# A change to a kernel

A Trainium2 kernel in raw Bass. Each change is traced through the code before it is run; then its result is given, and at the end why.

## The inputs

From the reference program:

~~~python
kernel_name = 'mk_gps_d1_gnn_r8_ea4e23'
~~~

The reference program's inputs, by name, type and shape:

~~~text
x: float32 [12500, 256]
src: int32 [212500]
dst: int32 [212500]
edge_weight: float32 [212500]
L0_gnn_weight: float32 [256, 256]
L0_mix_Wqkv: float32 [768, 256]
L0_mix_ln1_g: float32 [256]
L0_mix_ln1_b: float32 [256]
L0_mix_W1: float32 [256, 256]
L0_mix_b1: float32 [256]
L0_mix_W2: float32 [256, 256]
L0_mix_b2: float32 [256]
L0_mix_ln2_g: float32 [256]
L0_mix_ln2_b: float32 [256]
L0_ffn_attention_mask: float32 [8, 1, 1, 512]
L0_ffn_wr: float32 [256, 1]
L0_ffn_br: float32 [1]
L0_ffn_w1: float32 [256, 1024]
L0_ffn_b1: float32 [1024]
L0_ffn_w2: float32 [1024, 256]
L0_ffn_b2: float32 [256]
~~~

## The kernel

This version passes the check below. Parts that the changes do not touch are left out, as marked.

~~~python
import concourse.bass as bass
from concourse import mybir
from contextlib import ExitStack
import numpy as np
N, C, E, HEADS, HID, NQKV = 12500, 256, 212500, 8, 1024, 768
P = 128
CC = C // P
NT = (N + P - 1) // P
LASTROWS = N - (NT - 1) * P
KEEP = max(1, int(0.5 * N)) - 1
FP = -(-KEEP // (2 * P))
EPS_LN, EPS_ATTN = 1e-5, 1e-6
T = 13
SBE = T * P
NSB = -(-E // SBE)
EPAD = NSB * SBE
ETAIL = E - (NSB - 1) * SBE
# ... lines 18 to 20 left out
V = 6
QD = 4
NQ = NSB // QD
GS = 256
GP = GS // 2
RW = C + 2
RG = 8
NGMAX = (EPAD + NSB * NT + NT * (GS - 1)) // GS
NGROUPS = 1 + NGMAX + RG + 1
GJ = -(-NGROUPS // P)
DUMPP = NGROUPS * GP
LEAST = SBE // 2
NDUMP = NPR - LEAST
DUMPS = 4
# ... lines 35 to 41 stand in the diff
                                mybir.dt.uint32)
# ... lines 43 to 49 stand in the diff
    xnT_d = nc.dram_tensor("xn_transposed", [NT, P, C], F32).ap()
# ... lines 51 to 53 left out
    rows_d = nc.dram_tensor("sorted_rows", [2 * (DUMPP + DUMPS * NDUMP), RW], F32).ap()
    pairs_d = rows_d.rearrange("(q k) f -> q (k f)", k=2)
    gb_d = nc.dram_tensor("group_bucket", [GJ * P], I32).ap()
    with ExitStack() as ctx:
        def sb(name, shape, dt=F32):
            return ctx.enter_context(nc.sbuf_tensor(name, shape, dt))
        def sem(name):
            return ctx.enter_context(nc.semaphore(name))
# ... lines 62 to 69 left out
        ident = sb("ident", [P, P])
        ident_b = sb("ident_b", [P, P], BF16)
        before = sb("before", [P, P], BF16)
        ones_b = sb("ones_b", [P, P], BF16)
        zeros_b = sb("zeros_b", [P, 208], BF16)
        onesf = sb("onesf", [P, P])
# ... lines 76 to 80 left out
        meta = sb("meta", [P, 4], I32)
        rowbuf = sb("rowbuf", [P, 2 * S, RW])
        node = sb("node", [P, 12 * C])
# ... lines 84 to 94 left out
        firstb = sb("firstb", [P, NSB], I32)
        stats = sb("stats", [P, G, 6])
# ... lines 97 to 102 stand in the diff
        spare = sb("spare", [P, 1])
# ... lines 104 to 110 left out
        gcol = sb("gcol", [P, 1])
# ... lines 112 to 121 left out
        def half(at, n, of, dt=BF16):
            return of[:, at:at + n // 2].bitcast(dt)
        meta6 = half(0, T * V * NSB, tabs).rearrange("p (t v s) -> p t v s", t=T, v=V)
# ... lines 125 to 137 left out
        rsrc, rdst, rew, fbkt, floc, fdrel = (part(k * SBE, SBE) for k in range(6))
        browr = half(6 * SBE, SBE, acc, F16)
        at = 6 * SBE + SBE // 2
# ... lines 141 to 144 left out
        tabl = part(at, 16, NSB)
        bcmp = part(at + 16 * NSB, GJ, NT)
        at += QD * SBE
        prod_h = half(at, 2 * SBE, acc, F16).rearrange("p (k e) -> p k e", k=2)
        wmixs = part(at, 2 * CC * C)
        at += SBE
        wT = part(at, SBE)
        at += SBE
        bktA = half(at, SBE, acc).rearrange("p (t s) -> p t s", t=T)
# ... lines 154 to 157 left out
        drelT = rew
        dupA = half(3 * SBE, SBE, acc).rearrange("p (t s) -> p t s", t=T)
        dupe = half(3 * SBE + SBE // 2, SBE, acc).rearrange("p (t s) -> p t s", t=T)
        slotr, slotT = floc, fdrel
        slotI = slotT.bitcast(I32)
        si1, si2 = wT.bitcast(I32), rew.bitcast(I32)
# ... lines 164 to 171 stand in the diff
                 acc[:, 0:3 * GC // 2].bitcast(BF16).rearrange("p (t f) -> p t f", t=G)]
        gw_s = part(3456, CC, C, of=mb)
        buf = mb[:, 1792:1792 + QD * P + 1]
        tri = mb[:, 2306:2306 + P]
        onecol = half(2434, 2 * P, mb, F16)
# ... lines 177 to 193 left out
        wts, idx, place, rstd = (part(2560 + k * NT, NT, of=mb) for k in range(4))
        mv = part(2560 + 4 * NT, NT, 2, of=mb)
        scr = part(2560 + 6 * NT, 4 * NT, of=mb)
        ohb = half(2560 + 10 * NT, 4 * NT, mb).rearrange("p (k n) -> p k n", k=4)
        newt_t = part(2560 + 12 * NT, 3, NT, of=mb)
# ... lines 199 to 204 left out
        ps = ctx.enter_context(nc.psum_tensor("ps", [P, 8, 512], F32))
        HT, TRI, SLOT, TPX, SUPP = 0, 1, 2, 6, 7
# ... lines 207 to 210 left out
        (padset, src_in, dst_in, ew_in, wraw_in, iotas, consts, dstep, pstep) = (sem(n) for n in (
            "padset", "src_in", "dst_in", "ew_in", "wraw_in", "iotas", "consts", "dstep", "pstep"))
        (raw_ready, tab_mm, tab_read, viol_ready, viol_mm, flag_ready) = (sem(n) for n in (
            "raw_ready", "tab_mm", "tab_read", "viol_ready", "viol_mm", "flag_ready"))
        (browr_ready, brow_out, wmix_out, wmix_in, tabs_done) = (sem(n) for n in (
            "browr_ready", "brow_out", "wmix_out", "wmix_in", "tabs_done"))
        browb_in = [sem(f"browb_in{k}") for k in range(QD)]
        (ohT_ready, ht_mm, scan_done, pairs_ready, tri_mm, bias_ready, rts_ready, prod_made, slot_mm) = (
            sem(n) for n in ("ohT_ready", "ht_mm", "scan_done", "pairs_ready", "tri_mm", "bias_ready", "rts_ready",
                             "prod_made", "slot_mm"))
        (slotr_ready, slot_tr, slots_done, g_ready, cs_mm, d_ready, delta_mm, first_ready, first_mm) = (
            sem(n) for n in ("slotr_ready", "slot_tr", "slots_done", "g_ready", "cs_mm", "d_ready", "delta_mm",
# ... lines 223 to 231 stand in the diff
         pos_read, pos_ready, ohtA_ready, ohtB_ready, exp_mm, row_ready, meta_out, ds_out) = (sem(n) for n in (
# ... lines 233 to 235 left out
        win_in = [sem(f"win_in{k}") for k in range(2)]
        drw_out = [sem(f"drw_out{k}") for k in range(2)]
# ... lines 238 to 240 left out
        xnTb_in = [sem(f"xnTb_in{u}") for u in range(2)]
        (q_mm, kv_mm, elu_a, elu_v, kv_acc, kvb_ready) = (sem(n) for n in (
            "q_mm", "kv_mm", "elu_parts", "elu_done", "kv_acc", "kvb_ready"))
        q_out = [sem(f"q_out{k}") for k in range(2)]
        (qT_in, xnb_in, x_in, t_mm, x1_ready, x1T_mm, x1T_ready, h_mm, h_ready, y_mm, mix_done) = (sem(n) for n in (
# ... lines 246 to 262 stand in the diff
        xc_in = [sem(f"xc_in{s}") for s in range(2)]
        base_in = [sem(f"base_in{s}") for s in range(2)]
        EXP0, ROW0, LEFT0, MIX0 = PC, 2, 2, 1
        ELUA0, ELUV0, KVACC0, QOUT0 = 10, 6, 2, 16
        XNT0, SUP0, SPL0, RTS0, SLOT0, HT0 = 2, 2, 2, QD, 2, 2
# ... lines 268 to 271 left out
        NA = NT // 2
# ... lines 273 to 283 stand in the diff
                    step(h, k, att=2 * h + k)
            h = NA // 2
# ... lines 286 to 301 left out
            for h in range(NSB // 2 - 2, NSB // 2):
                for k in range(2):
                    step(h, k)
        xr = tiles_of(x[0:(NT - 1) * P, :])
# ... lines 306 to 311 stand in the diff
            def raw_load(a, d, landed):
                full = d[0:(NSB - 1) * SBE].rearrange("(s e) -> s e", e=SBE)
                sp.dma_start(a[0:112, :], full[0:112, :]).then_inc(landed, 16)
                sp.dma_start(a[112:NSB - 1, :], full[112:NSB - 1, :]).then_inc(landed, 16)
                sp.dma_start(a[NSB - 1:NSB, 0:ETAIL], row(d[(NSB - 1) * SBE:E])).then_inc(landed, 16)
            for k, (a, n) in enumerate(((wqkv, 6), (w1, 2), (w2, 2))):
                at = (0, 6, 8)[k]
# ... lines 319 to 342 left out
            sp.wait_ge(tab_read, 6)
            sp.dma_start(wmix_d[:, :], wmixs).then_inc(wmix_out, 16)
            sp.wait_ge(brow_out, 16)
            def browb_load(j, k, first=False):
                if not first:
# ... lines 348 to 357 stand in the diff
            def head_step(i, more):
                for s in range(2):
# ... lines 360 to 369 stand in the diff
                head_step(i, x_load)
            head_step(NG // 2 - 2, lambda s, g: x_load_last(s) if s else x_load(s, g))
            head_step(NG // 2 - 1, None)
            for j in range(2 * NG + 1, NQ):
# ... lines 374 to 380 stand in the diff
                sp.dma_start(win[:, k, :], sup_d[ds(first, P), :]).then_inc(win_in[k], 16)
# ... lines 382 to 400 left out
            def step(h, k, att=None, last_att=False, mix=None, front=False, back=False):
                i = 2 * h + k
                static = isinstance(i, int)
                if not static or i + 1 < NSB:
                    sp.wait_ge(exp_mm, EXP0 + PC * i)
                    window(i + 1, 1 - k)
                more = mix is not None and front and not (static and mix == NA - 1)
                if att is not None and not last_att:
                    sp.wait_ge(kv_mm, 2 * att + 1)
                    att_load(0, 2 * att + 2)
                if more:
                    sp.wait_ge(t_mm, mix + 1)
                    qT_load(mix + 1)
                if not static or i + 2 < NSB:
                    rows_in_window(i + 2, k, h + 2)
# ... lines 416 to 429 stand in the diff
                    qT_load(0)
                    xnb_load(0)
                    sp.dma_start(wmix, wmix_d[:, :]).then_inc(wmix_in, 16)
                if more:
                    sp.wait_ge(xnb_read, 2 * mix + 2)
                    xnb_load(mix + 1)
                if mix is not None and front:
                    sp.wait_ge(mix_done, MIX0 + mix)
                    x_back(mix, static and mix == NA - 1)
            sp.wait_ge(tabs_done, 1)
# ... lines 440 to 447 stand in the diff
            for i in range(2):
# ... lines 449 to 500 left out
        def _(pool):
            g = nc.gpsimd
            chain = Chain(pool, pstep)
            g_link = chain.link
# ... lines 505 to 513 left out
            g.memset(onesf[:, :], 1.0).then_inc(iotas, 1)
            g.memset(maskc[:, :], 1.0).then_inc(iotas, 1)
# ... lines 516 to 545 stand in the diff
                    hi, mid, lo = (sup_g[s][:, t, k * C:(k + 1) * C] for k in range(3))
                    r = r1t[:, n % 2, :]
                    pool.wait_ge(sup_ready, SUP0 + tile + 1)
                    g_link(g.tensor_tensor(r, r, hi, ALU.subtract))
# ... lines 550 to 566 stand in the diff
                pool.wait_ge(pos_ready, i + 1)
                pool.wait_ge(meta_out, i + 1)
                pool.wait_ge(ds_out, i + 1)
                pool.sem_inc(passed, 1)
                with pool.If(wide > 0):
                    g.tensor_tensor(dsg[:, :], dslot[:, k, :], firstb[:, ds(i, 1)].to_broadcast([P, S]),
                                    ALU.add).then_inc(dsg_ready, 1)
                    pool.wait_ge(dsg_ready, i + 1)
                    pool.wait_ge(row_ready, ROW0 + PC * (i + 1))
                    pool.sem_inc(passed, 1)
                    for s in range(S):
                        r = rowbuf[:, S * k + s, 0:C]
                        g.indirect_dma_start(g3[:, :], None, sup_d,
                                             bass.IndirectOffsetOnAxis(dsg[:, s:s + 1].bitcast(U32), 0)).then_inc(gath, 16)
                        pool.wait_ge(gath, 16 * (S * i + s + 1))
                        pool.sem_inc(passed, 1)
                        g.tensor_tensor(r, g3[:, 0:C], g3[:, C:2 * C], ALU.add).then_inc(gadd, 1)
                        pool.wait_ge(gadd, 2 * (S * i + s) + 1)
                        pool.sem_inc(passed, 1)
                        g.tensor_tensor(r, r, g3[:, 2 * C:3 * C], ALU.add).then_inc(gadd, 1)
                        pool.wait_ge(gadd, 2 * (S * i + s) + 2)
                        pool.sem_inc(passed, 1)
                for c in range(PC):
                    pool.wait_ge(row_ready, ROW0 + PC * i + c + 1)
                    pool.sem_inc(passed, 1)
                    g.indirect_dma_start(pairs_d, bass.IndirectOffsetOnAxis(posu[:, PC * k + c:PC * k + c + 1], 0),
                                         rowbuf[:, S * k + 2 * c:S * k + 2 * c + 2, :].rearrange("p a b -> p (a b)"),
                                         None).then_inc(scat[k], 16)
                    if c == 2 and not first:
                        pool.wait_ge(scat[1 - k], 16 * PC * (h + k))
# ... lines 597 to 603 stand in the diff
            pool.wait_ge(gb_in, 16)
            g.iota(bits[:, :, :], [[2, 16], [0, 6]], base=0, channel_multiplier=0).then_inc(bits_ready, 1)
            pool.wait_ge(mix_done, MIX0 + NA)
            steps = pool.value_load(meta[0:1, 1:2], min_val=1, max_val=NGMAX // RG + 1)
            with pool.Fori(0, steps) as i:
                for k in range(KB):
                    for h in range(2):
                        group = RG * i + 2 * k + h
                        at = pool.value_load(gb_row[0:1, ds(group + 1, 1)], min_val=0, max_val=(NT - 1) * C)
# ... lines 613 to 655 left out
        def _(pe):
# ... lines 657 to 709 left out
            def bases(j):
# ... lines 711 to 762 stand in the diff
                    last = tp(ps[:, SLOT + q, r * P:(r + 1) * P], slotr[:, (4 * q + r) * P:(4 * q + r + 1) * P], ident[:, :])
                last.then_inc(slot_tr, 1)
            pe.wait_ge(d_ready, 1)
            mm(ps[:, TRI, 0:NSB], tabl[:, 2, :], tabl[:, 3, :], start=True, stop=True).then_inc(delta_mm, 1)
# ... lines 767 to 909 left out
            with pe.Fori(0, steps) as i:
                for k in range(KB):
                    pe.wait_ge(r_in[k], 16 * (i + 1))
                    pe.wait_ge(sums_ready, KB * i + k + 1)
                    for h in range(2):
                        grp = RG * i + 2 * k + h
                        for t in range(2):
                            pe.wait_ge(ohw_ready, 2 * grp + t + 1)
# ... lines 918 to 920 left out
                        last.then_inc(grp_mm, 1)
# ... lines 922 to 934 stand in the diff
                pe.wait_ge(xc_in[s], 16 * (turn + 1))
                pe.wait_ge(x3T_ready, i + 1)
# ... lines 937 to 972 left out
        def _(act):
            A = nc.scalar.activation
# ... lines 975 to 988 left out
            tables = ((bktA,), (meta6[:, :, 3, :],), (t3(wT), meta6[:, :, 0, :]), (t3(drelT), meta6[:, :, 4, :]))
            for k, outs in enumerate(tables):
                for q in range(4):
                    job, n = 6 + 4 * k + q, min(4, T - 4 * q)
                    act.wait_ge(tab_mm, job + 1)
                    for o in outs:
# ... lines 995 to 1013 stand in the diff
                for k in range(QD):
                    A(rts[:, par, k, :], buf[:, k * P:(k + 1) * P], ACT.Identity,
# ... lines 1016 to 1033 stand in the diff
                act.wait_ge(drel_ready, i + 1)
                A(wl[:, k, :, 1], ps[:, PRM, 0:S * V].rearrange("p (s v) -> p s v", v=V)[:, :, 3],
                  ACT.Copy).then_inc(loc_ready, 1)
# ... lines 1037 to 1043 left out
            def elu_parts(n, u):
# ... lines 1045 to 1052 left out
                A(vext[:, u, :, 0:P], ps[:, KVPS + u, C:2 * C].rearrange("p (c f) -> p c f", c=CC), ACT.Copy,
                  scale=maskc[:, ds(n, 1)]).then_inc(elu_a, 1)
            def step(h, k, att=None, last_att=False, mix=None, front=False, back=False):
                i = 2 * h + k
                more = not isinstance(i, int) or i + 2 < NSB
                act.wait_ge(rows_left, i + 1)
                act.wait_ge(loc_ready, i + 1)
                act.wait_ge(w_ready, i + 1)
                act.wait_ge(drel_ready, i + 1)
                A(rowbuf[:, S * k:S * (k + 1), C:RW], wl[:, k, :, 0:2], ACT.Copy).then_inc(meta_out, 1)
                A(dslot[:, k, :], wl[:, k, :, 2], ACT.Copy).then_inc(ds_out, 1)
                if more:
                    act.wait_ge(meta_out, i + 1)
                    place_of(i + 2, k)
                if back:
                    act.wait_ge(h_mm, mix)
                    for m in range(CC):
                        A(hT[:, m, :], ps[:, HPS, m * C:(m + 1) * C], ACT.Gelu,
                          bias=b1_c[:, m:m + 1]).then_inc(h_ready, 1)
                evict(i, k, 0)
                evict(i, k, 1)
                if att is not None:
                    elu_parts(2 * att, 0)
                if more:
                    act.wait_ge(drw_out[k], 16 * (h + 1))
                    rows_of(i + 2, k)
                evict(i, k, 2)
                evict(i, k, 3)
                if att is not None:
                    elu_parts(2 * att + 1, 1)
                for c in range(4, PC):
                    evict(i, k, c)
                if mix is not None and front:
                    act.wait_ge(x1T_mm, mix + 1)
                    A(x1T.rearrange("p c r -> p (c r)"), ps[:, XTPS, :], ACT.Copy).then_inc(x1T_ready, 1)
                if mix is not None and not back:
                    A(spare[:, :], one[:, :], ACT.Gelu).then_inc(passed, 1)
# ... lines 1090 to 1127 left out
            act.wait_ge(fy_mm, FP - 2)
            hidden(FP - 1, 0)
        @block.vector
        def _(dve):
# ... lines 1132 to 1148 stand in the diff
            v.tensor_scalar(ident_h, cols[:, :], lane[:, 0:1], None, ALU.is_equal).then_inc(consts, 1)
            v.tensor_scalar(before[:, :], cols[:, :], lane[:, 0:1], None, ALU.is_gt).then_inc(consts, 1)
            v.tensor_scalar(tri, cols[:, :], lane[:, 0:1], None, ALU.is_gt).then_inc(consts, 1)
            v.tensor_scalar(maskc[:, NT - 1:NT], lane[:, 0:1], float(LASTROWS), None, ALU.is_lt).then_inc(consts, 1)
# ... lines 1153 to 1226 left out
            def quad(j, par, more=True):
                if more:
                    bucket_rows(j + 1, 1 - par, 0)
                quad_bases(j)
                if more:
                    for k in range(1, QD):
                        bucket_rows(j + 1, 1 - par, k)
                quad_slots(j, par)
                if more:
                    quad_counts(j + 1)
            dve.wait_ge(wmix_out, 16)
# ... lines 1238 to 1246 stand in the diff
                        chain.inc(v.bn_stats(stats[:, t, :], x_g[s][:, t, :]))
                    chain.wait()
                    dve.sem_inc(passed, 1)
# ... lines 1250 to 1260 stand in the diff
            for j in range(2 * NG, NQ):
                quad(j, j % 2, more=j + 1 < NQ)
            incl, before_b, tot, runs, xm, dlt, d1, d2 = (tabl[:, k, :] for k in (1, 0, 4, 5, 6, 7, 3, 8))
# ... lines 1264 to 1281 left out
            dve.wait_ge(cs_mm, 1)
            v_link(v.tensor_copy(cs, ps[:, HT, 0:NT]))
# ... lines 1284 to 1289 stand in the diff
            v.sem_inc(meta_ready, 1)
            v_link(v.tensor_scalar(pbc[:, :], ps[:, HT, P:P + 1], float(GP), float(GP), ALU.mult, ALU.add))
# ... lines 1292 to 1369 left out
            def norm_stats(a, src2):
                for u in range(2):
                    chain.inc(v.bn_stats(stats[:, a + u, :], src2[:, u, :]))
                chain.wait()
                dve.sem_inc(passed, 1)
                for u in range(2):
# ... lines 1376 to 1383 stand in the diff
                den = ps[:, TPS:TPS + 2, 0:CC * (P + 4)].rearrange("p u (c f) -> p u c f", c=CC)
# ... lines 1385 to 1387 left out
                chain.wait()
# ... lines 1389 to 1412 left out
            def second_norm(m):
# ... lines 1414 to 1416 left out
                chain.wait()
# ... lines 1418 to 1420 left out
                chain.wait()
# ... lines 1422 to 1428 stand in the diff
                left = NSB if not static else NSB - i
# ... lines 1430 to 1495 left out
            with dve.Fori(0, NG // 2) as i:
                chain.enter(i, 2 * (2 * G + 1))
                for s in range(2):
# ... lines 1499 to 1504 left out
                    chain.wait()
                    dve.sem_inc(passed, 1)
                    for t in range(G):
                        chain.inc(v.bn_aggr(mvs[:, t, :], stats[:, t, :]))
                    chain.wait()
# ... lines 1510 to 1517 stand in the diff
            v_link(v.tensor_tensor(wts[:, :], wts[:, :], rstd[:, :], ALU.mult))
# ... lines 1519 to 1522 left out
            wm, pen = scr[:, 0:NT], scr[:, NT:2 * NT]
# ... lines 1524 to 1549 left out
            chain.leave(16)
# ... lines 1551 to 1558 stand in the diff
                a, b_, d = scr[:, NT:2 * NT], scr[:, 2 * NT:3 * NT], 1
# ... lines 1560 to 1571 left out
            v_link(v.tensor_tensor(a, a, eqm, ALU.mult))
            v_link(v.tensor_tensor(a, a, gt, ALU.add))
# ... lines 1574 to 1583 stand in the diff
            v_link(v.tensor_tensor(place[:, :], a, b_, ALU.add))
            with dve.Fori(0, NG // 2) as i:
                for s in range(2):
                    n = 2 * i + s
                    dve.wait_ge(sel_left, n + 1)
# ... lines 1589 to 1623 left out
        self.eng, self.sem, self.n, self.i = eng, sem, 0, None
    def inc(self, ins):
        ins.then_inc(self.sem, 1)
        self.n += 1
    def enter(self, i, per):
        self.before, self.n, self.i, self.per = self.n, 0, i, per
# ... lines 1630 to 1632 left out
    def wait(self):
        at = self.n if self.i is None else self.before + self.i * self.per + self.n
        self.eng.wait_ge(self.sem, at)
# ... lines 1636 to 1656 left out
~~~

## The check

Each version is built for the chip and then run in the instruction-level simulator with its race detector on. The run must end, and the outputs must be finite and agree with the reference within bounds. A version can fail by a data race, a semaphore race, a deadlock, NaN or inf, wrong values, a read of memory that it has not written, or a refusal by the build. The simulator fills memory that was never written with NaN and refuses most reads of bytes that still belong to an earlier tile. The race detector takes semaphore waits and drains, with what follows from them, as order. Queue order serves between TensorE's matmuls and transposes, except in the row-tile case below; on another engine it does not order a compute instruction's write after an earlier compute instruction's read, whatever the distance. It also counts as data races, when nothing orders them, two engines on one PSUM bank and 32-partition quadrant, reads included; two matmuls from different row tiles of one tiling mode into one bank and quadrant; and two Pool instructions in which different Q7 cores both read or both write the same 16 partitions, the cores being counted from each operand's start partition. A wait on an engine's compute instruction covers its earlier compute instructions. Most reads of SBUF or PSUM bytes last written under another tensor's name are refused, padding included.

## Change 1, to the kernel above

~~~diff
--- before.py
+++ after.py
@@ -35,7 +35,8 @@
 KB, BT = 4, 4
 G = 7
 NG = NT // G
-CLEARS = (0, 39, 63, NT + RG - 1)
+CLEARS = NT + RG - 1
+MIDSB = NSB // 2
 def gps_layer_kernel(nc, x, src, dst, edge_weight, gnn_w, wqkv, ln1_g, ln1_b, w1, b1, w2, b2,
                      ln2_g, ln2_b, wr, br, fw1, fb1, fw2, fb2, out):
     F32, BF16, F16, I32, U32 = (mybir.dt.float32, mybir.dt.bfloat16, mybir.dt.float16, mybir.dt.int32,
@@ -43,7 +44,7 @@
     ALU, ACT, AX = mybir.AluOpType, mybir.ActivationFunctionType, mybir.AxisListType
     ds = bass.ds
     SIGN = -2147483648
-    NEWTON = 2 + 3 * 3
+    NEWTON = 3 + 3 * 3
     brow_d = nc.dram_tensor("bucket_rows", [NSB, SBE], F16).ap()
     drel_d = nc.dram_tensor("slot_rows_in_window", [NSB, S * P], BF16).ap()
     xn_d = nc.dram_tensor("xn_rows", [NT * P, C], F32).ap()
@@ -97,6 +98,7 @@
         mvs = sb("mvs", [P, G, 2])
         newt = sb("newt", [P, 3, 8])
         rs = sb("rs", [P, G])
+        nb = sb("nb", [P, G])
         rz = sb("rz", [P, 2 * HEADS])
         tk = sb("tk", [P, 8])
         tki = tk[:, :].bitcast(I32)
@@ -164,8 +166,9 @@
         x_g = [part(0, G, C, of=node), part(0, G, C, of=mb)]
         r1t = part(G * C, 2, C, of=node)
         zrow = part(G * C + 2 * C, 2 * RW, of=node)
-        pf_row = node[0:1, 2820:2820 + NT + RG - 1].bitcast(I32)
-        gb_pj = node[:, 2940:2940 + GJ].bitcast(I32)
+        pf_row = node[0:1, 2820:2820 + CLEARS].bitcast(I32)
+        pf_late = node[0:1, 2926:2926 + CLEARS].bitcast(I32)
+        gb_pj = node[:, 3032:3032 + GJ].bitcast(I32)
         rowflat = rowbuf[:, :, :].rearrange("p a b -> p (a b)")
         xnT_g = [rowflat[:, s * GC:(s + 1) * GC].rearrange("p (t c) -> p t c", t=G) for s in range(2)]
         sup_g = [rowflat[:, 2 * GC:2 * GC + 3 * GC // 2].bitcast(BF16).rearrange("p (t f) -> p t f", t=G),
@@ -223,9 +226,10 @@
                              "first_ready", "first_mm"))
         (meta_ready, gb_ready, gb_out, gb_in, del_ready) = (sem(n) for n in (
             "meta_ready", "gb_ready", "gb_out", "gb_in", "del_ready"))
-        cleared = [sem(f"cleared{k}") for k in range(3)]
+        cleared, cleared_first, clear_ok = sem("cleared"), sem("cleared_first"), sem("clear_ok")
         xg_in = [sem(f"xg_in{s}") for s in range(2)]
         xg_out = [sem(f"xg_out{s}") for s in range(2)]
+        xn_out = [sem(f"xn_out{s}") for s in range(2)]
         (xn_ready, tr_mm, xnT_ready, sup_mm, sup_ready, rest_ready, spl_done) = (sem(n) for n in (
             "xn_ready", "tr_mm", "xnT_ready", "sup_mm", "sup_ready", "rest_ready", "spl_done"))
         (ohs_ready, rhs_ready, perm_mm, w_ready, drel_ready, loc_ready, drelT_mm, drw_ready, g_made, pos_mm,
@@ -246,17 +250,18 @@
             "qT_in", "xnb_in", "x_in", "t_mm", "x1_ready", "x1T_mm", "x1T_ready", "h_mm", "h_ready", "y_mm",
             "mix_done"))
         fw_in, w_in, w2_in, t_read, xnb_read = (sem(n) for n in ("fw_in", "w_in", "w2_in", "t_read", "xnb_read"))
-        rows_left = sem("rows_left")
+        stage_free = sem("stage_free")
+        rows_left, norm_ready = sem("rows_left"), sem("norm_ready")
         passed, bits_ready = sem("passed"), sem("bits_ready")
         r_in = [sem(f"rows_in{k}") for k in range(KB)]
-        (ohw_ready, grp_mm, acc_done, cnt_ready, cnt_mm, final_cnt, final_mm) = (sem(n) for n in (
-            "ohw_ready", "grp_mm", "acc_done", "cnt_ready", "cnt_mm", "final_cnt", "final_mm"))
-        (x3_ready, x3T_mm, x3T_ready, fh_mm, fh_ready, fy_mm, o_ready) = (sem(n) for n in (
-            "x3_ready", "x3T_mm", "x3T_ready", "fh_mm", "fh_ready", "fy_mm", "o_ready"))
+        (ohw_ready, grp_mm, acc_done, cnt_ready, cnt_mm) = (sem(n) for n in (
+            "ohw_ready", "grp_mm", "acc_done", "cnt_ready", "cnt_mm"))
+        (x3T_mm, x3T_ready, fh_mm, fh_ready, fy_mm, o_ready) = (sem(n) for n in (
+            "x3T_mm", "x3T_ready", "fh_mm", "fh_ready", "fy_mm", "o_ready"))
         sums_ready = sem("sums_ready")
-        (rows_ready, base_out, base_free, take_ready, take_mm, sel_ready, sel_left, idu_ready,
+        (rows_ready, base_out, base_free, sel_ready, sel_left, idu_ready,
          fo_out, fo_free) = (sem(n) for n in (
-             "rows_ready", "base_out", "base_free", "take_ready", "take_mm", "sel_ready", "sel_left",
+             "rows_ready", "base_out", "base_free", "sel_ready", "sel_left",
              "idu_ready", "fo_out", "fo_free"))
         prod_ready, prod_read = sem("prod_ready"), sem("prod_read")
         sel_out = [sem(f"sel_out{s}") for s in range(2)]
@@ -273,11 +278,9 @@
         block = ctx.enter_context(nc.Block())
         tiles_of = lambda d: d.rearrange("(t p) c -> t p c", p=P)
         lanes = lambda d: d.rearrange("t p c -> p t c")
-        def clear(eng, part_):
-            with eng.Fori(CLEARS[part_], CLEARS[part_ + 1]) as i:
-                at = eng.value_load(pf_row[0:1, ds(i, 1)], min_val=0, max_val=(NGROUPS - 1) * GS)
-                eng.dma_start(rows_d[ds(at, GS), :].rearrange("(p k) f -> p (k f)", p=P),
-                              zrow[:, :]).then_inc(cleared[part_], 16)
+        def clear(eng, table, i, done):
+            at = eng.value_load(table[0:1, ds(i, 1)], min_val=0, max_val=2 * DUMPP)
+            eng.dma_start(rows_d[ds(at, GS), :].rearrange("(p k) f -> p (k f)", p=P), zrow[:, :]).then_inc(done, 16)
         def blocks_of_main(eng, step, chain=None, mixed=0):
             with eng.Fori(0, NA // 2) as h:
                 for k in range(2):
@@ -306,6 +309,8 @@
         @block.sync
         def _(sp):
             sp.sem_inc(base_free, BASE0)
+            sp.sem_inc(stage_free, 1)
+            sp.sem_inc(xg_out[1], 32)
             for k in range(2):
                 sp.sem_inc(q_out[k], QOUT0)
             row = lambda d: d.rearrange("(a b) -> a b", a=1)
@@ -348,10 +353,15 @@
                     sp.wait_ge(ohT_ready, QD * (j - 1) + k + 1)
                 sp.dma_start(browb[:, k, :], brow_d[ds(QD * j + k, 1), :].to_broadcast([P, SBE])).then_inc(
                     browb_in[k], 16)
-            def stage_out(s, g):
+            def stage_out(s, g, i, more):
+                sp.wait_ge(xg_out[1 - s], 32 * (i + 1))
+                sp.sem_inc(stage_free, 1)
                 sp.wait_ge(xn_ready, G * (g + 1))
-                sp.dma_start(lanes(tiles_of(xn_d)[ds(g * G, G)]), x_g[s]).then_inc(xg_out[s], 16)
+                sp.dma_start(lanes(tiles_of(xn_d)[ds(g * G, G)]), x_g[s]).then_inc(xn_out[s], 16)
                 sp.wait_ge(xnT_ready, XNT0 + G * (g + 1))
+                if more:
+                    sp.wait_ge(xn_out[s], 16 * (i + 1))
+                    more(s, g + 2)
                 sp.dma_start(lanes(xnT_d[ds(g * G, G)]), xnT_g[s]).then_inc(xg_out[s], 16)
                 sp.wait_ge(spl_done, SPL0 + G * (g + 1))
                 sp.dma_start(lanes(tiles_of(sup_d[0:NT * P])[ds(g * G, G)]), sup_g[s]).then_inc(xg_out[s], 16)
@@ -360,10 +370,7 @@
                     for j in (1, 2):
                         for k in range(QD):
                             browb_load(4 * i + 2 * s + j, k)
-                    stage_out(s, 2 * i + s)
-                    if more:
-                        sp.wait_ge(xg_out[s], 48 * (i + 1))
-                        more(s, 2 * i + 2 + s)
+                    stage_out(s, 2 * i + s, i, more)
             for k in range(QD):
                 browb_load(0, k, first=True)
             with sp.Fori(0, NG // 2 - 2) as i:
@@ -374,7 +381,8 @@
                 for k in range(QD):
                     browb_load(j, k)
             for s in range(2):
-                sp.wait_ge(xg_out[s], 48 * (NG // 2))
+                sp.wait_ge(xg_out[s], 32 * (s + NG // 2))
+                sp.wait_ge(xn_out[s], 16 * (NG // 2))
             sp.wait_ge(first_ready, 2)
             def window(i, k):
                 first = sp.value_load(firstb[0:1, ds(i, 1)], min_val=0, max_val=N - 1)
@@ -416,14 +424,16 @@
                     sp.wait_ge(ohtB_ready, i + 1)
                     rows_read(i + 2, k)
                 if att is not None:
+                    for c in range(2 if not last_att else CLEARS - 1 - 4 * (NA // 2)):
+                        clear(sp, pf_late, 2 * att + c + 1, cleared)
                     if not last_att:
                         sp.wait_ge(kv_mm, 2 * att + 2)
                         att_load(1, 2 * att + 3)
                     sp.wait_ge(elu_v, ELUV0 + 6 * att + 5)
                     sp.dma_start(lanes(qT_d[ds(2 * att, 2)]), qTb[k]).then_inc(q_out[k], 16)
                 if last_att:
-                    for kk_ in range(3):
-                        sp.wait_ge(cleared[kk_], 16 * (CLEARS[kk_ + 1] - CLEARS[kk_]))
+                    sp.wait_ge(cleared, 16 * (CLEARS - 1))
+                    sp.sem_inc(clear_ok, 1)
                     for kk_ in range(2):
                         sp.wait_ge(q_out[kk_], QOUT0 + 16 * (NA - NA // 2 - kk_))
                     sp.wait_ge(kv_mm, NT)
@@ -440,8 +450,12 @@
             window(0, 0)
             for u in range(2):
                 att_load(u, u)
-            sp.wait_ge(meta_ready, 1)
-            clear(sp, 0)
+            sp.wait_ge(flag_ready, 2)
+            early = sp.value_load(meta[0:1, 3:4], min_val=1, max_val=CLEARS)
+            with sp.Fori(0, early) as i:
+                clear(sp, pf_row, i, cleared_first)
+            sp.wait_ge(cleared_first, 16 * early)
+            sp.sem_inc(clear_ok, 1)
             sp.wait_ge(gb_ready, 1)
             sp.dma_start(gb_d.rearrange("(j p) -> p j", p=P), gb_pj,
                          allow_slow_non_contiguous=True).then_inc(gb_out, 16)
@@ -516,30 +530,10 @@
             g.memset(kvb[:, :, :], 0.0).then_inc(iotas, 1)
             g.iota(qiota, [[1, NPR]], base=0, channel_multiplier=0,
                    allow_small_or_imprecise_dtypes=True).then_inc(iotas, 1)
-            pool.wait_ge(tab_mm, 6 + 4)
-            pool.wait_ge(browr_ready, 1)
-            g.memset(dupA, 0.0).then_inc(padset, 1)
-            pool.wait_ge(padset, 5)
             pool.wait_ge(tab_read, TAB)
             pool.wait_ge(ew_in, 48)
-            def tables(at, n):
-                q = ds(at, n)
-                w_, r_ = wT.rearrange("p (t s) -> p t s", t=T)[:, :, q], drelT.rearrange("p (t s) -> p t s", t=T)[:, :, q]
-                chain.inc(g.tensor_tensor(w_, w_, meta6[:, :, 0, q], ALU.subtract))
-                chain.inc(g.tensor_tensor(meta6[:, :, 5, q], r_, meta6[:, :, 4, q], ALU.subtract))
-                chain.wait()
-                pool.sem_inc(passed, 1)
-                g_link(g.tensor_copy(meta6[:, :, 1, q], w_))
-                chain.inc(g.tensor_tensor(meta6[:, :, 2, q], w_, meta6[:, :, 1, q], ALU.subtract))
-                for d in range(1, T):
-                    same = dupe[:, d:T, 0:n]
-                    g_link(g.tensor_tensor(same, bktA[:, d:T, q], bktA[:, 0:T - d, q], ALU.subtract))
-                    pool.sem_inc(passed, 1)
-                    g_link(g.tensor_scalar(same, same, 0.0, None, ALU.is_equal))
-                    g_link(g.tensor_tensor(dupA[:, d:T, q], dupA[:, d:T, q], same, ALU.add))
-            TABN = 16
             with pool.Fori(0, NG // 2) as i:
-                chain.enter(i, 2 * G * 2 + 4 + 3 * (T - 1))
+                chain.enter(i, 2 * G * 2)
                 for n in range(2 * G):
                     s, t = n // G, n % G
                     tile = 2 * G * i + n
@@ -550,17 +544,18 @@
                     pool.sem_inc(passed, 1)
                     g_link(g.tensor_copy(mid, r))
                     g.tensor_tensor(lo, r, mid, ALU.subtract).then_inc(spl_done, 1)
-                tables(TABN * i, TABN)
             chain.leave(NG // 2)
-            tables(TABN * (NG // 2), NSB - TABN * (NG // 2))
+            w_, r_ = (a.rearrange("p (t s) -> p t s", t=T) for a in (wT, drelT))
+            chain.inc(g.tensor_tensor(w_, w_, meta6[:, :, 0, :], ALU.subtract))
+            chain.inc(g.tensor_tensor(meta6[:, :, 5, :], r_, meta6[:, :, 4, :], ALU.subtract))
             chain.wait()
+            g_link(g.tensor_copy(meta6[:, :, 1, :], w_))
+            g_link(g.tensor_tensor(meta6[:, :, 2, :], w_, meta6[:, :, 1, :], ALU.subtract))
             pool.sem_inc(rest_ready, 1)
             pool.wait_ge(meta_ready, 1)
-            clear(pool, 2)
-            for k in range(3):
-                pool.wait_ge(cleared[k], 16 * (CLEARS[k + 1] - CLEARS[k]))
-            pool.wait_ge(flag_ready, 1)
+            pool.wait_ge(flag_ready, 2)
             pool.wait_ge(first_ready, 2)
+            pool.wait_ge(clear_ok, 1)
             wide = pool.value_load(meta[0:1, 2:3], min_val=0, max_val=NSB)
             def step(h, k, first=False):
                 i = 2 * h + k
@@ -597,7 +592,11 @@
                         pool.sem_inc(rows_left, 1)
             step(0, 0, first=True)
             step(0, 1)
-            with pool.Fori(1, NSB // 2) as h:
+            with pool.Fori(1, MIDSB // 2) as h:
+                for k in range(2):
+                    step(h, k)
+            pool.wait_ge(clear_ok, 2)
+            with pool.Fori(MIDSB // 2, NSB // 2) as h:
                 for k in range(2):
                     step(h, k)
             pool.sem_inc(acc_done, ACC0)
@@ -711,52 +710,54 @@
                 pe.wait_ge(pairs_ready, j + 1)
                 pe.wait_ge(bias_ready, j)
                 mm(ps[:, TRI, 0:QD], tri, small[:, 2, :], start=True, stop=True).then_inc(tri_mm, 1)
-            def slots(j):
-                for k in range(QD):
-                    pe.wait_ge(prod_made, 2 * QD + QD * j + k + 1)
-                    pe.sem_inc(passed, 1)
-                    for b in range(4):
-                        last = mm(ps[:, SLOT + b, 0:416], onecol[:, ds(P - 1 - (QD * j + k), P)],
-                                  prod_h[:, k % 2, 416 * b:416 * (b + 1)], start=False, stop=False)
-                    last.then_inc(slot_mm, 1)
-            def quad(j, par, more=True):
+            def slots(j, k):
+                pe.wait_ge(prod_made, 2 * QD + QD * j + k + 1)
+                pe.sem_inc(passed, 1)
+                for b in range(4):
+                    last = mm(ps[:, SLOT + b, 0:416], onecol[:, ds(P - 1 - (QD * j + k), P)],
+                              prod_h[:, k % 2, 416 * b:416 * (b + 1)], start=False, stop=False)
+                last.then_inc(slot_mm, 1)
+            def xn_transpose(i, s, t):
+                n = 2 * G * i + G * s + t
+                pe.wait_ge(xn_ready, n + 1)
+                pe.wait_ge(xnT_ready, XNT0 + n)
+                for c in range(CC):
+                    last = tp(ps[:, TPX, c * P:(c + 1) * P], x_g[s][:, t, c * P:(c + 1) * P], ident[:, :])
+                last.then_inc(tr_mm, 1)
+            def support(i, s, t):
+                n = 2 * G * i + G * s + t
+                if t + 1 < G:
+                    xn_transpose(i, s, t + 1)
+                pe.wait_ge(xnT_ready, XNT0 + n + 1)
+                pe.wait_ge(sup_ready, SUP0 + n)
+                for c in range(CC):
+                    last = mm(ps[:, SUPP, 0:C], xnT_g[s][:, t, c * P:(c + 1) * P], gw_s[:, c, :],
+                              start=c == 0, stop=c == CC - 1)
+                last.then_inc(sup_mm, 1)
+            def quad(j, par, more=True, tile=lambda k: None):
                 if more:
                     heads(j + 1, 1 - par)
-                slots(j)
+                for k in range(QD):
+                    slots(j, k)
+                    tile(k)
                 if more:
                     bases(j + 1)
-            def support(i, s):
-                first = 2 * G * i + G * s
-                for t in range(G + 1):
-                    if t < G:
-                        n = first + t
-                        pe.wait_ge(xn_ready, n + 1)
-                        pe.wait_ge(xnT_ready, XNT0 + n)
-                        for c in range(CC):
-                            last = tp(ps[:, TPX, c * P:(c + 1) * P], x_g[s][:, t, c * P:(c + 1) * P], ident[:, :])
-                        last.then_inc(tr_mm, 1)
-                    if t > 0:
-                        n = first + t - 1
-                        pe.wait_ge(xnT_ready, XNT0 + n + 1)
-                        pe.wait_ge(sup_ready, SUP0 + n)
-                        for c in range(CC):
-                            last = mm(ps[:, SUPP, 0:C], xnT_g[s][:, t - 1, c * P:(c + 1) * P], gw_s[:, c, :],
-                                      start=c == 0, stop=c == CC - 1)
-                        last.then_inc(sup_mm, 1)
             pe.wait_ge(w_in, 16 * 10)
             heads(0, 0)
             bases(0)
             with pe.Fori(0, NG // 2) as i:
                 for s in range(2):
-                    support(i, s)
-                    for j in range(2):
-                        quad(4 * i + 2 * s + j, j)
+                    xn_transpose(i, s, 0)
+                    quad(4 * i + 2 * s, 0, tile=lambda k: support(i, s, k))
+                    quad(4 * i + 2 * s + 1, 1, tile=lambda k: support(i, s, QD + k) if QD + k < G else None)
             for j in range(2 * NG, NQ):
                 quad(j, j % 2, more=j + 1 < NQ)
             slot_bounds(False, True).then_inc(slot_mm, 1)
             pe.wait_ge(g_ready, 2)
             mm(ps[:, HT, 0:NT], tabl[:, 0, :], tabl[:, 1, 0:NT], start=True, stop=True)
             mm(ps[:, HT, P:P + 1], tri, gcol[:, :], start=True, stop=True).then_inc(cs_mm, 1)
+            pe.wait_ge(g_ready, 3)
+            mm(ps[0:1, HT, P + 1:P + 2], tabl[:, 13, 0:1], onesf[:, 0:1], start=True, stop=True).then_inc(cs_mm, 1)
             pe.wait_ge(slotr_ready, 4)
             for q in range(4):
                 for r in range(min(4, T - 4 * q)):
@@ -922,13 +923,13 @@
             with pe.Fori(0, 16) as i:
                 pe.wait_ge(cnt_ready, i + 1)
                 mm(ps[:, 0, 0:3], ones_b[:, :], cntb[:, :], start=True, stop=True).then_inc(cnt_mm, 1)
-            pe.wait_ge(final_cnt, 1)
+            pe.wait_ge(cnt_ready, 17)
             mm(ps[:, 0, 0:NT], ones_b[:, :], ohb[:, 0, 0:NT], start=True, stop=True)
             mm(ps[:, 1, 0:NT], ones_b[:, :], ohb[:, 1, 0:NT], start=True, stop=True)
-            mm(ps[:, 2, 0:NT], before[:, :], ohb[:, 1, 0:NT], start=True, stop=True).then_inc(final_mm, 1)
-            pe.wait_ge(take_ready, 1)
+            mm(ps[:, 2, 0:NT], before[:, :], ohb[:, 1, 0:NT], start=True, stop=True).then_inc(cnt_mm, 1)
+            pe.wait_ge(cnt_ready, 18)
             mm(ps[:, 3, 0:NT], ones_b[:, :], ohb[:, 2, 0:NT], start=True, stop=True)
-            mm(ps[:, 3, NT:2 * NT], before[:, :], ohb[:, 2, 0:NT], start=True, stop=True).then_inc(take_mm, 1)
+            mm(ps[:, 3, NT:2 * NT], before[:, :], ohb[:, 2, 0:NT], start=True, stop=True).then_inc(cnt_mm, 1)
             pe.wait_ge(fw_in, 32)
             pe.wait_ge(sel_ready, G + 3)
             def served_transpose(i, s, turn):
@@ -995,19 +996,24 @@
                         last = A(o[:, 4 * q:4 * q + n, :],
                                  ps[:, job % 8, 0:n * P].rearrange("p (t s) -> p t s", t=n), ACT.Copy)
                     last.then_inc(tab_read, 1)
-            def support(i, s):
-                first = 2 * G * i + G * s
-                for t in range(G + 1):
-                    if t < G:
-                        n = first + t
-                        act.wait_ge(tr_mm, n + 1)
-                        A(xnT_g[s][:, t, :], ps[:, TPX, 0:C], ACT.Copy).then_inc(xnT_ready, 1)
-                    if t > 0:
-                        n, u = first + t - 1, (s * G + t - 1) % 2
-                        act.wait_ge(sup_mm, n + 1)
-                        act.wait_ge(spl_done, n + 1)
-                        A(r1t[:, u, :], ps[:, SUPP, 0:C], ACT.Copy)
-                        A(sup_g[s][:, t - 1, 0:C], ps[:, SUPP, 0:C], ACT.Copy).then_inc(sup_ready, 1)
+            def normalise(i, s):
+                act.wait_ge(norm_ready, 2 * i + s + 1)
+                for t in range(G):
+                    A(x_g[s][:, t, :], x_g[s][:, t, :], ACT.Identity, scale=rs[:, t:t + 1],
+                      bias=nb[:, t:t + 1]).then_inc(xn_ready, 1)
+            def xnT_tile(i, s, t):
+                act.wait_ge(tr_mm, 2 * G * i + G * s + t + 1)
+                if t == 0:
+                    act.wait_ge(stage_free, 2 * i + s + 1)
+                A(xnT_g[s][:, t, :], ps[:, TPX, 0:C], ACT.Copy).then_inc(xnT_ready, 1)
+            def support(i, s, t):
+                n = 2 * G * i + G * s + t
+                if t + 1 < G:
+                    xnT_tile(i, s, t + 1)
+                act.wait_ge(sup_mm, n + 1)
+                act.wait_ge(spl_done, n + 1)
+                A(r1t[:, (s * G + t) % 2, :], ps[:, SUPP, 0:C], ACT.Copy)
+                A(sup_g[s][:, t, 0:C], ps[:, SUPP, 0:C], ACT.Copy).then_inc(sup_ready, 1)
             def ranks(j, par):
                 act.wait_ge(bias_ready, j + 1)
                 act.wait_ge(prod_made, QD * (j + 1))
@@ -1016,18 +1022,19 @@
                       bias=small[:, 3, k:k + 1]).then_inc(rts_ready, 1)
             with act.Fori(0, NG // 2) as i:
                 for s in range(2):
-                    support(i, s)
-                    for j in range(2):
+                    normalise(i, s)
+                    xnT_tile(i, s, 0)
+                    for j, tiles in enumerate(((0, 1, 2, 3), (4, 5, 6))):
                         ranks(4 * i + 2 * s + j, j)
+                        for t in tiles:
+                            support(i, s, t)
             for j in range(2 * NG, NQ):
                 ranks(j, j % 2)
             act.wait_ge(slot_mm, SLOT0 + NSB + 1)
             for b in range(4):
                 A(slotr[:, 416 * b:416 * (b + 1)], ps[:, SLOT + b, 0:416], ACT.Copy).then_inc(slotr_ready, 1)
-            act.wait_ge(meta_ready, 1)
-            clear(act, 1)
             for s in range(2):
-                act.wait_ge(xg_out[s], 48 * (NG // 2))
+                act.wait_ge(xg_out[s], 32 * (s + NG // 2))
             act.wait_ge(consts, 7)
             def place_of(i, k):
                 act.wait_ge(w_ready, i + 1)
@@ -1132,17 +1139,14 @@
             v = nc.vector
             chain = Chain(dve, dstep)
             v_link = chain.link
-            def newton(var, y, t):
-                v_link(v.tensor_scalar(t.bitcast(I32), var.bitcast(I32), 1, None, ALU.logical_shift_right))
+            def inv_sqrt(var, y, t, w):
+                v_link(v.tensor_scalar(w, var, EPS_LN, None, ALU.add))
+                v_link(v.tensor_scalar(t.bitcast(I32), w.bitcast(I32), 1, None, ALU.logical_shift_right))
                 v_link(v.tensor_scalar(y.bitcast(I32), t.bitcast(I32), -1.0, 1597463007.0, ALU.mult, ALU.add))
                 for _ in range(3):
                     v_link(v.scalar_tensor_tensor(t, y, -0.5, y, ALU.mult, ALU.mult))
-                    v_link(v.tensor_tensor(t, t, var, ALU.mult))
+                    v_link(v.tensor_tensor(t, t, w, ALU.mult))
                     v_link(v.scalar_tensor_tensor(y, t, 1.5, y, ALU.add, ALU.mult))
-            pad = slice(ETAIL, SBE)
-            v.memset(rsrc[96:P, pad].bitcast(I32), NT * P - 1).then_inc(padset, 1)
-            v.memset(rdst[96:P, pad].bitcast(I32), 0).then_inc(padset, 1)
-            v.memset(rew[96:P, pad], 0.0).then_inc(padset, 1)
             dve.wait_ge(iotas, 8)
             v.tensor_scalar(ident[:, :], cols[:, :], lane[:, 0:1], None, ALU.is_equal).then_inc(consts, 1)
             v.tensor_scalar(ident_b[:, :], cols[:, :], lane[:, 0:1], None, ALU.is_equal).then_inc(consts, 1)
@@ -1238,9 +1242,16 @@
             dve.wait_ge(tab_mm, 6)
             for k in range(QD):
                 bucket_rows(0, 0, k)
+            dve.wait_ge(tab_read, 6 + 4)
+            dve.wait_ge(tab_mm, 6 + 4)
+            v_link(v.memset(dupA, 0.0))
+            for d in range(1, T):
+                same = dupe[:, d:T, :]
+                v_link(v.tensor_tensor(same, bktA[:, d:T, :], bktA[:, 0:T - d, :], ALU.is_equal))
+                v_link(v.tensor_tensor(dupA[:, d:T, :], dupA[:, d:T, :], same, ALU.add))
             quad_counts(0)
             with dve.Fori(0, NG // 2) as i:
-                chain.enter(i, 2 * (2 * G + 1 + NEWTON + 4))
+                chain.enter(i, 2 * (2 * G + NEWTON + 4))
                 for s in range(2):
                     dve.wait_ge(xg_in[s], 32 * (i + 1))
                     for t in range(G):
@@ -1250,11 +1261,9 @@
                     for t in range(G):
                         chain.inc(v.bn_aggr(mvs[:, t, :], stats[:, t, :]))
                     chain.wait()
-                    v_link(v.tensor_scalar(newt[:, 1, 0:G], mvs[:, :, 1], EPS_LN, None, ALU.add))
-                    newton(newt[:, 1, 0:G], rs[:, :], newt[:, 0, 0:G])
-                    for t in range(G):
-                        v.tensor_scalar(x_g[s][:, t, :], x_g[s][:, t, :], mvs[:, t, 0:1], rs[:, t:t + 1],
-                                        ALU.subtract, ALU.mult).then_inc(xn_ready, 1)
+                    inv_sqrt(mvs[:, :, 1], rs[:, :], newt[:, 0, 0:G], newt[:, 1, 0:G])
+                    v.scalar_tensor_tensor(nb[:, :], mvs[:, :, 0], -1.0, rs[:, :], ALU.mult,
+                                           ALU.mult).then_inc(norm_ready, 1)
                     for j in range(2):
                         quad(4 * i + 2 * s + j, j)
             chain.leave(NG // 2)
@@ -1284,6 +1293,18 @@
             v_link(v.tensor_scalar(tk[:, 3:4], cs[:, NT - 1:NT], float(GS), float(GS), ALU.mult, ALU.add))
             v_link(v.tensor_scalar(pf_row[:, 0:NT], cs[0:1, :], float(GS), None, ALU.mult))
             v_link(v.tensor_scalar(pf_row[:, NT:], cols[0:1, 0:RG - 1], float(GS), tk[0:1, 3:4], ALU.mult, ALU.add))
+            lastg, early_b = tabl[:, 13, 1:2], tabl[:, 13, 0:1]
+            v_link(v.tensor_scalar(lastg, gcol[:, :], float(GP), float(-GP), ALU.mult, ALU.add))
+            v_link(v.tensor_tensor(lastg, runs[:, MIDSB - 1:MIDSB], lastg, ALU.is_gt))
+            v_link(v.tensor_scalar(early_b, runs[:, MIDSB - 1:MIDSB], 0.0, None, ALU.is_gt))
+            v.tensor_tensor(early_b, early_b, lastg, ALU.mult).then_inc(g_ready, 1)
+            dve.wait_ge(cs_mm, 2)
+            v_link(v.tensor_scalar(early_b[0:1, :], ps[0:1, HT, P + 1:P + 2], 1.0, None, ALU.min))
+            v_link(v.tensor_scalar(meta[0:1, 3:4], early_b[0:1, :], float(CLEARS - 1), 1.0, ALU.mult, ALU.add))
+            v_link(v.tensor_scalar(lastg[0:1, :], early_b[0:1, :], -1.0, 1.0, ALU.mult, ALU.add))
+            v_link(v.tensor_scalar(early_b[0:1, :], early_b[0:1, :], float(2 * DUMPP), None, ALU.mult))
+            v_link(v.tensor_scalar(pf_late, pf_row, lastg[0:1, 0:1], early_b[0:1, 0:1], ALU.mult, ALU.add))
+            v.sem_inc(flag_ready, 1)
             v_link(v.tensor_copy(meta[:, 0:1], cs[:, NT - 1:NT]))
             v_link(v.tensor_scalar(meta[:, 1:2], cs[:, NT - 1:NT], float(RG - 1), None, ALU.add))
             v_link(v.tensor_scalar(meta[:, 1:2], meta[:, 1:2], 3, None, ALU.logical_shift_right))
@@ -1376,8 +1397,7 @@
                     chain.inc(v.bn_aggr(mvs[:, a + u, :], stats[:, a + u, :]))
                 chain.wait()
             def norm_factors(a, n):
-                v_link(v.tensor_scalar(newt[:, 1, a:a + n], mvs[:, a:a + n, 1], EPS_LN, None, ALU.add))
-                newton(newt[:, 1, a:a + n], rs[:, a:a + n], newt[:, 0, a:a + n])
+                inv_sqrt(mvs[:, a:a + n, 1], rs[:, a:a + n], newt[:, 0, a:a + n], newt[:, 1, a:a + n])
             FRONT, BACK = 0, 2
             def attention(m):
                 dve.wait_ge(t_mm, m + 1)
@@ -1422,7 +1442,7 @@
                 dve.wait_ge(x_in, 32 * (m + 1))
                 v.tensor_tensor(acc[:, ds(2 * C * m, 2 * C)].rearrange("p (u c) -> p u c", u=2), y2, xb,
                                 ALU.add).then_inc(mix_done, 1)
-            MIXED = (3 + 1 + 4) + (1 + 4) + (1 + NEWTON) + 4
+            MIXED = (3 + 1 + 4) + (1 + 4) + NEWTON + 4
             def step(h, k, att=None, last_att=False, mix=None, front=False, back=False):
                 i = 2 * h + k
                 static = isinstance(i, int)
@@ -1510,8 +1530,7 @@
                     v_link(v.tensor_copy(mv[:, ds(G * n, G), :], mvs[:, :, :]))
             chain.leave(NG // 2)
             dve.wait_ge(prod_read, PROD0 + NT)
-            v_link(v.tensor_scalar(newt_t[:, 1, :], mv[:, :, 1], EPS_LN, None, ALU.add))
-            newton(newt_t[:, 1, :], rstd[:, :], newt_t[:, 0, :])
+            inv_sqrt(mv[:, :, 1], rstd[:, :], newt_t[:, 0, :], newt_t[:, 1, :])
             v_link(v.tensor_reduce(tk[:, 5:6], vec2[:, WR, :], AX.X, ALU.add))
             v_link(v.tensor_scalar(scr[:, 0:NT], mv[:, :, 0], tk[:, 5:6], None, ALU.mult))
             v_link(v.tensor_tensor(wts[:, :], wts[:, :], scr[:, 0:NT], ALU.subtract))
@@ -1551,8 +1570,8 @@
             decode(key, taken, tki[:, 3:4])
             gt, eqm = ohb[:, 0, 0:NT], ohb[:, 1, 0:NT]
             v_link(v.tensor_scalar(gt, wm, tk[:, 3:4], None, ALU.is_gt))
-            v.tensor_scalar(eqm, wm, tk[:, 3:4], None, ALU.is_equal).then_inc(final_cnt, 1)
-            dve.wait_ge(final_mm, 1)
+            v.tensor_scalar(eqm, wm, tk[:, 3:4], None, ALU.is_equal).then_inc(cnt_ready, 1)
+            dve.wait_ge(cnt_mm, 17)
             v_link(v.tensor_reduce(tk[:, 4:5], ps[:, 0, 0:NT], AX.X, ALU.add))
             v_link(v.tensor_scalar(tk[:, 4:5], tk[:, 4:5], -1.0, float(KEEP), ALU.mult, ALU.add))
             def prefix(total, low, e0):
@@ -1574,10 +1593,10 @@
             v_link(v.tensor_tensor(wts[:, :], wts[:, :], a, ALU.mult))
             take, other = ohb[:, 2, 0:NT], scr[:, 0:NT]
             v_link(v.tensor_copy(take, a))
-            v.sem_inc(take_ready, 1)
+            v.sem_inc(cnt_ready, 1)
             v_link(v.tensor_scalar(other, a, -1.0, 1.0, ALU.mult, ALU.add))
             v_link(v.tensor_scalar(idx[:, :], cols[:, 0:NT], float(P), lane[:, 0:1], ALU.mult, ALU.add))
-            dve.wait_ge(take_mm, 1)
+            dve.wait_ge(cnt_mm, 18)
             a, b_ = prefix(ps[:, 3, 0:NT], ps[:, 3, NT:2 * NT], e0)
             v_link(v.scalar_tensor_tensor(b_, a, -2.0, idx[:, :], ALU.mult, ALU.add))
             v_link(v.scalar_tensor_tensor(b_, b_, float(KEEP), other, ALU.add, ALU.mult))
~~~

### Trace

1. Hunks in order.
- `CLEARS` becomes 105, `MIDSB` is new, and `NEWTON` goes to 12.
- `nb` is a new SBUF tensor; `pf_late` is new and `gb_pj` moves within `node`.
- Semaphores: `cleared_first`, `clear_ok`, `xn_out`, `stage_free` and `norm_ready` are added; the three `cleared` become one; `final_*` and `take_*` fold into `cnt_*`.
- `clear` handles a single group.
- sp: `stage_out` is reordered, clears move into attention steps, and an `early` loop is added.
- pool: the `dupA` memset, `padset` wait and `tables` go; bulk `meta6` work and two `clear_ok` waits come in.
- pe: support tiles interleave with `slots`, and an extra matmul writes the HT bank.
- act: it now normalises `x_g`.
- dve: `inv_sqrt` replaces `newton`, three pad memsets are removed, dup counting moves here, and the early flag is computed.

2. Constants. N=12500 gives NT=98, and E=212500 with SBE=1664 gives NSB=128. ETAIL = 212500 - 127*1664 = 1172. NG=14, CLEARS=98+7=105 and MIDSB=64.

3. `node` layout: `pf_row` 2820..2925, `pf_late` 2926..3031, `gb_pj` from 3032. NGMAX = (212992+12544+24990)//256 = 978, NGROUPS = 988 and GJ = 8, so it ends at 3040, inside 3072. There is no overlap.

4. Late clears. Attention turns 0..47 clear indices 2*att+1 and 2*att+2, hence 1..96. The last turn, 48, runs 104-96 = 8 trips for 97..104. That is 104 increments of 16, matching `sp.wait_ge(cleared, 16 * (CLEARS - 1))`. Index 0 is always in the early loop, since `early` is 1 or 105.

5. If `early_b` is 1, every late clear goes to row 2*DUMPP with nothing ordering one against the next. Does that branch run? It needs `runs[:, 63]` to exceed (gcol-1)*128 in some bucket, meaning half the edges already reach a bucket's last group. With edges spread evenly over buckets the flag is 0 and `pf_late` equals `pf_row`. This stays a data-dependent risk, not a certain fault.

6. `stage_out`. For i=0, s=0 it waits `xg_out[1]` >= 32, supplied by `sp.sem_inc(xg_out[1], 32)`. For s=1 it waits `xg_out[0]` >= 32, the two output DMAs of s=0. In a middle trip i=3, s=0 needs 128 = 32 + 3*32. The end waits `32 * (s + NG // 2)` give 224 and 256, which equal the totals. `stage_free` starts at 1 and reaches 2i+s+2 before tile 0 of stage 2i+s, enough for act's 2i+s+1.

7. Does the refill of `x_g[s]` overtake its readers? `more` runs after `xnT_ready` for the stage, which follows the PE transposes, and after `xn_out[s]` >= 16(i+1). The two waits cover these two readers.

8. `nb` and `rs` have one buffer. Act reads them in `normalise`, then runs `ranks`, which raises `rts_ready`. The next stage's DVE writes follow two `quad` calls that consume act's ranks. The exact wait inside `quad_slots` is left out, but PE also needs this work before it makes `slot_mm`.

9. Chain counts. `inv_sqrt` makes 1+1+1+9 = 12 links, so a half trip is 7+7+12+4 = 30, matching `2 * (2 * G + NEWTON + 4)`. The pool loop has two links per tile over 14 tiles, 28 in total, matching `2 * G * 2`. `MIXED` loses its separate 1 because `NEWTON` absorbs it.

10. Semaphore folding: `cnt_ready` reaches 16 in the loop, then 17 and 18; `cnt_mm` gives 17 and 18 likewise. The pairs agree.

11. `dupA` on DVE: bktA is written by jobs 6..9, and `dve.wait_ge(tab_read, 6 + 4)` covers those. The region aliases `fbkt`, and the old `browr_ready` wait is gone; the producer of `browr` is not printed, so this stays open.

12. Removed block on DVE: the memsets of `rsrc`, `rdst` and `rew` at `[96:P, pad]`, pad = 1172..1663, each with `.then_inc(padset, 1)`. Does anything else write row 127 there? `raw_load` writes rows 0..111 and 112..126 in full, and row 127 only over `0:ETAIL`. No added line fills the 492 remaining columns of row 127. These were the values NT*P-1, 0 and 0.0 that made padding edges harmless.

13. Who waited on the memsets? The old memset rows 96..126 overlap the full-row loads of the same columns. The passing kernel therefore had to order each load after its memset, or report a write-write race and perhaps erase edges. The printed `raw_load` has no wait, so the order lies before its calls, in left-out sp lines.

14. The memsets incremented only `padset`. Pool's `padset` 5 was three from DVE, one from `dupA`, and one unprinted. `dupA` waited on `tab_mm` >= 10, after the loads, so a wait before the loads can draw only on the three DVE increments plus the unprinted one. The diff removes four of five increments and only one wait. Any remaining `padset` wait meant to cover the three memsets needs at least 3, and the semaphore now reaches only 1. In that case sp stops before the edge loads, `src_in` and `ew_in` never rise, and PE, DVE and Pool wait for ever.

15. Could the order have come from a later DVE semaphore such as `consts`? That is possible, since a wait on an engine's compute instruction covers its earlier compute instructions. Then the loads run and row 127, columns 1172..1663, is read unwritten by the table building; the simulator holds NaN there. Either path fails.

16. Ranking. The lost pad initialisation is certain on every schedule. The semaphore named for it is most naturally awaited by sp before the raw loads, which is met before any read of the pad. A hang is the likelier first failure, an unwritten read the second; the open points of steps 5 and 11 come later.

Verdict before the run: it deadlocks (chance of passing: 12 in 100).

### Result

The version deadlocked.

~~~text
DeadlockException: Deadlock detected!
simulate(): machine quiescent with 50 timeline(s) still parked — deadlock:
  core 0 I-1489: parked on SemWait { wait: SyncWait { sync_type: semaphore, id: 111, ant_name: Some("tab_read"), wait_mode: sem_ge_imm, wait_value: Some(22), wait_reg: None }, receive_overhead_ns: 8 }
  core 0 I-4080: parked on SemWait { wait: SyncWait { sync_type: semaphore, id: 109, ant_name: Some("raw_ready"), wait_mode: sem_ge_imm, wait_value: Some(2), wait_reg: None }, receive_overhead_ns: 29 }
  core 0 I-61: parked on SemWait { wait: SyncWait { sync_type: semaphore, id: 100, ant_name: Some("padset"), wait_mode: sem_ge_imm, wait_value: Some(4), wait_reg: None }, receive_overhead_ns: 0 }
  core 0 I-7201: parked on SemWait { wait: SyncWait { sync_type: semaphore, id: 110, ant_name: Some("tab
~~~

## Trying a fix

Step 14 found this fault: I-61 is parked on `padset` at 4, while the three deleted DVE memsets leave one increment. The parked `raw_ready` 2 and `tab_read` 22 likely follow from it. Restoring the memsets supplies both the count and the pad values; lowering the wait would not.

~~~diff
--- before.py
+++ after.py
@@ -1148,4 +1148,8 @@
                     v_link(v.tensor_tensor(t, t, w, ALU.mult))
                     v_link(v.scalar_tensor_tensor(y, t, 1.5, y, ALU.add, ALU.mult))
+            pad = slice(ETAIL, SBE)
+            v.memset(rsrc[96:P, pad].bitcast(I32), NT * P - 1).then_inc(padset, 1)
+            v.memset(rdst[96:P, pad].bitcast(I32), 0).then_inc(padset, 1)
+            v.memset(rew[96:P, pad], 0.0).then_inc(padset, 1)
             dve.wait_ge(iotas, 8)
             v.tensor_scalar(ident[:, :], cols[:, :], lane[:, 0:1], None, ALU.is_equal).then_inc(consts, 1)
~~~

Three memsets plus the one unprinted increment make 4, the value I-61 waits for, and row 127 gets its padding back before the loads. No chain count changes, since the memsets are not linked. The hang may have hidden later faults: `dupA` over `fbkt` on DVE, the reuse of `nb`, or the late clears reading `zrow` while attention runs. The counts recounted in the trace agree, so passing is likelier than not. Chance of passing: 72 in 100.

The patched version passed the check.

The pass confirms the cause and cures the fault: the memsets supply the missing increments and the pad values. The patch takes back only the deletion of the three memsets; the rest of the change stays. "The three deleted DVE memsets leave one increment" omits a fourth deletion, `g.memset(dupA, 0.0).then_inc(padset, 1)`, which the patch rightly leaves out. The pass also bears out that the parked waits on `raw_ready` and `tab_read` followed from the fault, though the lines that link them are left out; the patched version was not run on a chip.

## Why change 1 failed

The deciding rule comes from the code and the message: a wait for more increments than the program still makes is never met. In the passing kernel the left-out wait was met by the memsets together with the unprinted increment. A chip would hang too, since the Trainium skill's page on debugging hangs lists unsatisfiable semaphore waits as a cause; not run there.

The trace in hindsight. Step 14 decided it, though it rested on a left-out wait, put at "at least 3"; the message gives 4. Steps 13 and 15 also leaned on unseen order; the message settles that `padset` was a semaphore waited on.

Step 6 is false in "reaches 2i+s+2 before tile 0": act's wait enforces only 2i+s+1, the initial 1 plus the increments of stages 0 to 2i+s-1. The increment of stage 2i+s may come later.

The patched version keeps the single `nb` and `dupA` on DVE, and the race detector reported nothing there, so the open points of steps 8 and 11 were no fault in this run. Step 5 is also wrong in "With edges spread evenly over buckets the flag is 0": column `MIDSB - 1` of `runs`, read as that step reads it, counts a bucket's pairs up to the middle super-block, so each bucket's edges must also be spread over the super-blocks. Its risk stays open for other inputs.

To carry over. When a change deletes initialising writes that carry semaphore increments, recount every remaining wait on that semaphore, and check which other write fills the same bytes.
